# A change to a kernel

A Trainium2 kernel in raw Bass. Each change is traced through the code before it is run; then its result is given, and at the end why.

## The inputs

From the reference program:

~~~python
kernel_name = 'mk_seq_postln_d2_jaxref_r8_5b15f9'
~~~

The reference program's inputs, by name, type and shape:

~~~text
L0_attn_x: float32 [1, 1024, 512]
L0_attn_w_attn: float32 [1536, 512]
L0_attn_w_proj: float32 [512, 512]
L0_attn_adapter_wte: float32 [10, 512]
L0_attn_gating: float32 [1]
L0_ffn_Wq: float32 [64, 512]
L0_ffn_Wr: float32 [48, 64]
L0_ffn_aux_keys: float32 [128, 64]
L0_ffn_aux_values: float32 [128, 512]
L0_ffn_Wvd: float32 [32, 512]
L0_ffn_Wvu: float32 [512, 32]
L0_ffn_Wu1: float32 [128, 512]
L0_ffn_bu1: float32 [128]
L0_ffn_Wu2: float32 [1, 128]
L0_ffn_bu2: float32 [1]
L0_ffn_gate_w1: float32 []
L0_ffn_gate_bias: float32 []
L0_ffn_log_rel: float32 [128]
L1_attn_Wq: float32 [512, 512]
L1_attn_Wk: float32 [512, 128]
L1_attn_Wv: float32 [512, 128]
L1_attn_Wo: float32 [512, 512]
L1_ffn_gate_w: float32 [1376, 512]
L1_ffn_up_w: float32 [1376, 512]
L1_ffn_down_w: float32 [512, 1376]
L1_ffn_gate_scale: float32 []
L1_ffn_up_scale: float32 []
L1_ffn_down_scale: float32 []
~~~

## The kernel

This version passes the check below. Parts that the changes do not touch are left out, as marked.

~~~python
from contextlib import ExitStack
import numpy as np
import concourse.bass as bass
from concourse import mybir
F32 = mybir.dt.float32
BF16 = mybir.dt.bfloat16
ALU = mybir.AluOpType
ACT = mybir.ActivationFunctionType
AX = mybir.AxisListType.X
P = 128
T, C = 1024, 512
H, D = 32, 16
NT = T // P
KC = C // P
CH = T // 512
R = 4
NG = H // R
KV1 = 8
NPART = 3
PAIRS = [(0, 0), (1, 0), (2, 0), (0, 1), (1, 1), (0, 2)]
KS = len(PAIRS) * D
KM = KS + NPART
VW = 32
ADP = 10
HPT = P // D
BOT, RDIM, NSLOT, VB, HU = 64, 48, 128, 32, 128
INTER = 1376
NI = -(-INTER // P)
# ... lines 29 to 36 stand in the diff
    assert offset % 4 == 0 and (n * size) % 4 == 0
    ap = arena[0:parts, offset // 4:offset // 4 + n * size // 4]
    if dtype != F32:
        ap = ap.bitcast(dtype)
    if len(dims) > 1:
        names = "abcd"[:len(dims)]
        ap = ap.rearrange(f"p ({' '.join(names)}) -> p {' '.join(names)}",
                          **{k: int(v) for k, v in zip(names, dims)})
    return ap
class Chain:
    def __init__(self, engine, semaphore):
        self.engine, self.semaphore, self.count = engine, semaphore, 0
    def __call__(self, instruction):
        self.count += 1
        instruction.then_inc(self.semaphore, 1)
        self.engine.wait_ge(self.semaphore, self.count)
def build(nc, d, out):
    with ExitStack() as stack:
        def sb(name, shape, dtype=F32):
            return stack.enter_context(nc.sbuf_tensor(name, shape, dtype))
        x_tok = sb("x_tok", [P, NT, C])
        xT = sb("xT", [P, KC, T])
        v_tok = sb("v_tok", [P, NT, C])
        ident = sb("ident", [P, P])
        ident_b = sb("ident_b", [P, P], BF16)
        maskb = sb("maskb", [P, P], BF16)
        arena_o = sb("arena_o", [P, 8192])
        arena_s = sb("arena_s", [P, 12288])
        arena_p = sb("arena_p", [P, 4096])
        v_grp = sb("v_grp", [P, 2, NT, R, VW])
        arena_w = sb("arena_w", [P, 6144])
        arena_f = sb("arena_f", [P, 4096])
        small = sb("small", [P, 2600])
        psum = stack.enter_context(nc.psum_tensor("psum", [P, 8, 512], F32))
        q_parts = [nc.dram_tensor(f"q_parts{n}", [H, NPART, D, T], BF16, kind="Internal").ap()
                   for n in range(2)]
        k_parts = [nc.dram_tensor(f"k_parts{n}", [h, NPART, D, T], BF16, kind="Internal").ap()
                   for n, h in ((0, H), (1, KV1))]
        wq_b = view(small, 0, [KC, BOT])
        wr_b = view(small, 1024, [RDIM], parts=BOT)
        akey_b = view(small, 1216, [NSLOT], parts=BOT)
        av_b = view(small, 1728, [KC, NSLOT])
        wvd_b = view(small, 3776, [KC, VB])
        wvu_b = view(small, 4288, [C], parts=VB)
        wu1_b = view(small, 6336, [KC, HU])
        wu2_b = view(small, 8384, [1])
        bu1_b = view(small, 8388, [1])
        logrel_b = view(small, 8392, [NSLOT])
        scal = view(small, 8904, [7])
        bu2, gate_w1, gate_bias, gating, s_gate, s_up, s_down = (scal[:, n:n + 1] for n in range(7))
        ones = view(small, 8932, [P])
        eps = view(small, 9444, [1])
        load_and_project(nc, d, 0, dict(
            x_tok=x_tok, xT=xT, v_tok=v_tok, arena_o=arena_o, arena_p=arena_p, arena_w=arena_w,
            arena_f=arena_f, ident=ident, ident_b=ident_b, maskb=maskb, psum=psum, v_grp=v_grp,
            arena_s=arena_s, q_parts=q_parts[0], k_parts=k_parts[0], ones=ones, eps=eps,
            small_loads=[
# ... lines 94 to 96 left out
                *[(scal[:, n:n + 1], d[k]) for n, k in enumerate(
# ... lines 98 to 100 left out
        attention(nc, 0, arena_o, arena_s, arena_p, v_tok, v_grp, ident_b, maskb,
                  q_parts[0], k_parts[0], psum)
        finish_attention(nc, 0, d, x_tok, xT, v_tok, arena_o, arena_s, arena_w,
# ... lines 104 to 107 left out
        load_and_project(nc, d, 1, dict(
            x_tok=x_tok, xT=xT, v_tok=v_tok, arena_o=arena_o, arena_p=arena_p, arena_w=arena_w,
            arena_f=arena_f, ident=ident, ident_b=ident_b, maskb=maskb, psum=psum, v_grp=v_grp,
            arena_s=arena_s, q_parts=q_parts[1], k_parts=k_parts[1], ones=ones, eps=eps, small_loads=[]))
        attention(nc, 1, arena_o, arena_s, arena_p, v_tok, v_grp, ident_b, maskb,
                  q_parts[1], k_parts[1], psum)
        finish_attention(nc, 1, d, x_tok, xT, v_tok, arena_o, arena_s, arena_w,
                         view(arena_w, 12288, [KC, C]), ident, eps, psum)
        swiglu(nc, d, x_tok, xT, arena_o, arena_s, arena_f, s_gate, s_up, s_down, eps, psum, out)
class Phase:
# ... lines 118 to 122 left out
    def sem(self, name):
        self.sems.append(self.nc.alloc_semaphore(f"{self.name}_{name}"))
        return self.sems[-1]
    def block(self):
        return self.stack.enter_context(self.nc.Block())
    def __exit__(self, *what):
        self.stack.__exit__(*what)
        if self.recycle and what[0] is None:
            self.nc.clear_and_free_semaphores(self.sems)
            self.nc.all_engine_barrier()
def load_and_project(nc, d, layer, m):
    nk = 4 if layer == 0 else 1
    n_out = C + nk * P + (C if layer == 0 else P)
    vw = C if layer == 0 else P
    w = view(m["arena_w"], 0, [KC, n_out])
    cos = view(m["arena_p"], 0, [T])
    sin = view(m["arena_p"], 4096, [T])
    parts = view(m["arena_p"], 8192, [2, NPART, 512], BF16)
    rot = view(m["arena_p"], 8192 + 6144, [P])
    q_rot = view(m["arena_o"], 0, [KC, T])
# ... lines 143 to 146 left out
    psum, xT, v_tok = m["psum"], m["xT"], m["v_tok"]
    units = [("q", t, c) for t in range(KC) for c in range(CH)] \
        + [("k", t, c) for t in range(nk) for c in range(CH)]
# ... lines 150 to 153 left out
    with Phase(nc, f"proj{layer}") as ph:
# ... lines 155 to 163 left out
        def _(sp):
            n_loads = 0
            if layer == 0:
                for k in range(KC):
                    sp.dma_start(xT[:, k, :], d["xT"][P * k:P * k + P, :]).then_inc(loaded, 16)
                    sp.dma_start(w[:, k, :], d["w0"][P * k:P * k + P, :]).then_inc(loaded, 16)
                    n_loads += 2
            sp.dma_start(rot, d["rot"]).then_inc(tables, 16)
            sp.dma_start(cos, d[f"cos{layer}"]).then_inc(tables, 16)
            sp.dma_start(sin, d[f"sin{layer}"]).then_inc(tables, 16)
            if layer == 0:
                n_aux = 0
                for dst, src in ((m["ident"][:, :], d["ident"]),
                                 (view(m["arena_f"], 0, [KC, C]), d["wo0"].rearrange("(k p) n -> p k n", p=P)),
                                 *m["small_loads"]):
                    if len(dst.shape) == 3 and len(src.shape) == 2:
                        src = src.rearrange("p (k n) -> p k n", k=KC)
                    sp.dma_start(dst, src).then_inc(aux_loaded, 16)
                    n_aux += 1
            for n, (kind, t, c) in enumerate(units):
                sp.wait_ge(lo_ready, n + 1)
                dest = m["q_parts"] if kind == "q" else m["k_parts"]
                for j in range(NPART):
                    sp.dma_start(dest[HPT * t:HPT * t + HPT, j, :, 512 * c:512 * c + 512],
                                 parts[:, n % 2, j, :]).then_inc(stored[n % 2], 16)
            for side in range(2):
                sp.wait_ge(stored[side], 16 * NPART * (n_units // 2))
            if layer == 0:
                sp.wait_ge(aux_loaded, 16 * n_aux)
        @block.tensor
        def _(pe):
            if layer == 0:
# ... lines 196 to 204 left out
            for n, (kind, t, c) in enumerate(units):
                if n >= 2:
                    pe.wait_ge(raw_ready, n - 1)
                col = (0 if kind == "q" else C) + P * t
                for k in range(KC):
                    last = pe.matmul(psum[:, n % 2, :], w[:, k, col:col + P],
# ... lines 211 to 223 left out
        def _(act):
            def high(n):
                act.wait_ge(sum_ready, n + 1)
                if n >= 2:
                    act.wait_ge(stored[n % 2], 16 * NPART * (n // 2))
                act.copy(parts[:, n % 2, 0, :], rotated(n)).then_inc(hi_ready, 1)
            for n in range(n_units):
# ... lines 231 to 234 left out
                act.copy(raw[:, n % 2, :], psum[:, n % 2, :]).then_inc(raw_ready, 1)
# ... lines 236 to 238 left out
            for t in range(NT):
                act.wait_ge(v_ready, t + 1)
                act.copy(v_tok[:, t, 0:vw], psum[:, 4 + t % 2, 0:vw]).then_inc(v_copied, 1)
        @block.vector
        def _(dve):
# ... lines 244 to 250 left out
            for n, (kind, t, c) in enumerate(units):
# ... lines 252 to 260 left out
        def _(pool):
            if layer == 0:
                pool.memset(m["v_grp"][:, :, :, :, D:VW], 1.0).then_inc(consts, 1)
                pool.memset(m["ones"], 1.0).then_inc(consts, 1)
                pool.memset(m["eps"], EPS).then_inc(consts, 1)
                pool.memset(m["maskb"][:, :], 0.0).then_inc(consts, 1)
                pool.memset(m["ident_b"][:, :], 0.0).then_inc(consts, 1)
                pool.wait_ge(consts, 5)
                pool.affine_select(out=m["maskb"][:, :], in_=m["maskb"][:, :], compare_op=ALU.is_ge,
                                   fill=-BIG, base=0, pattern=[[-1, P]], channel_multiplier=1)\
                    .then_inc(consts, 1)
                pool.affine_select(out=m["ident_b"][:, :], in_=m["ident_b"][:, :],
                                   compare_op=ALU.not_equal, fill=1.0, base=0, pattern=[[-1, P]],
# ... lines 274 to 276 left out
            for n, (kind, t, c) in enumerate(units):
# ... lines 278 to 293 left out
def adapter(nc, d, y_ad, arena_o, arena_w, arena_f, ident, gating, psum):
    q_rot = view(arena_o, 0, [KC, T])
    w = view(arena_w, 0, [KC, 3 * C])
    AW = HPT * ADP
    HT = NT // 2
# ... lines 299 to 303 left out
    mx = view(arena_f, 12864, [HT, H])
# ... lines 305 to 307 left out
    def heads(a):
        return a.rearrange("p t (h a) -> p t h a", a=ADP)
    with Phase(nc, "adapter") as ph:
        loaded, chain_s = ph.sem("loaded"), ph.sem("chain")
        kv_ready, bd_ready = ph.sem("kv_ready"), ph.sem("bd_ready")
        scores_ready, shifted, exped, prob_ready = (ph.sem(n) for n in
                                                    ("scores_ready", "shifted", "exped", "prob_ready"))
# ... lines 315 to 318 left out
        def _(sp):
            sp.dma_start(a_rep, d["a_repT"].rearrange("(k p) n -> p k n", p=P)).then_inc(loaded, 16)
            sp.dma_start(hm_k, d["hm_k"]).then_inc(loaded, 16)
            sp.dma_start(hm_v, d["hm_v"]).then_inc(loaded, 16)
            sp.wait_ge(loaded, 48)
        @block.tensor
        def _(pe):
# ... lines 326 to 335 left out
            for half in range(2):
# ... lines 337 to 343 left out
                last.then_inc(scores_ready, 1)
# ... lines 345 to 361 left out
        def _(act):
            for half in range(2):
# ... lines 364 to 367 left out
                for i in range(HT):
                    n = HT * half + i
                    act.wait_ge(pT_ready, n + 1)
                    if n >= 2:
                        act.wait_ge(y_ready, n - 1)
                    act.copy(pT[:, n % 2, :, :], psum[0:AW, 4 + n % 2, :].rearrange(
                        "p (t q) -> p t q", q=P)).then_inc(pT_copied, 1)
                    act.wait_ge(y_ready, n + 1)
                    act.copy(y_ad[:, n, :], psum[:, 6 + n % 2, :]).then_inc(y_copied, 1)
        @block.vector
        def _(dve):
            link = Chain(dve, chain_s)
            dve.wait_ge(kv_ready, 1)
            dve.wait_ge(loaded, 48)
            link(dve.tensor_tensor(
                ak_bd.rearrange("p t (h a) -> p t h a", a=ADP),
                psum[:, 6, 0:KC * ADP].rearrange("p (t o a) -> p t o a", o=1, a=ADP)
                .broadcast_to([P, KC, HPT, ADP]),
                hm_k.rearrange("p (t h a) -> p t h a", t=1, a=1).broadcast_to([P, KC, HPT, ADP]),
                ALU.mult))
            dve.tensor_tensor(
                av_bd.rearrange("p t (h f) -> p t h f", f=D),
                psum[0:AW, 7, :].rearrange("p (t h f) -> p t h f", h=HPT, f=D),
                hm_v.rearrange("p (t h f) -> p t h f", t=1, f=1).broadcast_to([AW, KC, HPT, D]),
                ALU.mult).then_inc(bd_ready, 1)
            for half in range(2):
                dve.wait_ge(scores_ready, half + 1)
                if half:
                    dve.wait_ge(exped, 1)
                ps = heads(psum[:, 0:HT, 0:H * ADP])
                wide = [P, HT, H, ADP]
                link(dve.tensor_reduce(mx, ps, AX, ALU.max))
                dve.tensor_tensor(heads(sc), ps, mx.rearrange("p t (h o) -> p t h o", o=1)
                                  .broadcast_to(wide), ALU.subtract).then_inc(shifted, 1)
                dve.wait_ge(exped, half + 1)
                dve.wait_ge(shifted, half + 1)
                link(dve.tensor_reduce(mx, heads(prob), AX, ALU.add))
                link(dve.reciprocal(mx, mx))
                link(dve.tensor_scalar(mx, mx, gating, None, ALU.mult))
                dve.tensor_tensor(heads(prob), heads(prob), mx.rearrange("p t (h o) -> p t h o", o=1)
                                  .broadcast_to(wide), ALU.mult).then_inc(prob_ready, 1)
def attention(nc, layer, arena_o, arena_s, arena_p, v_tok, v_grp, ident_b, maskb,
              q_parts, k_parts, psum):
    kr = R if layer == 0 else 1
    scale = float(D) ** -0.5
    q_st = view(arena_s, 0, [2, CH, R * 512], BF16)
    k_max = view(arena_s, 16384, [2, R * T], BF16)
    k_exp = view(arena_s, 32768, [2, R * T], BF16)
    pr = view(arena_p, 0, [NP_RING, 2, 512])
    o_raw = view(arena_o, 0, [NG, T])
    with Phase(nc, f"att{layer}", recycle=layer == 0) as ph, ExitStack() as own:
        mx = own.enter_context(nc.sbuf_tensor(f"mx{layer}", [P, CH, R * 4], F32))
        md = own.enter_context(nc.sbuf_tensor(f"md{layer}", [P, R * 4], F32))
        mst = own.enter_context(nc.sbuf_tensor(f"mst{layer}", [P, 2, NPART, R * 4], BF16))
        mT = own.enter_context(nc.sbuf_tensor(f"mT{layer}", [NPART * R * 4, 2, P], BF16))
        q_loaded = [[ph.sem(f"q_loaded{s}{c}") for c in range(CH)] for s in range(2)]
        max_loaded = [[ph.sem(f"max_loaded{s}{c}") for c in range(CH)] for s in range(2)]
# ... lines 425 to 455 stand in the diff
        def _(sp):
            def load_q(g, s, c):
                for j0, n in ((0, 3), (3, 2), (5, 1)):
                    sp.dma_start(
                        q_st[D * j0:D * (j0 + n), s, c, :].rearrange("p (h t) -> p h t", h=R),
                        q_parts[bass.ds(R * g, R), 0:n, :, 512 * c:512 * c + 512]
                        .rearrange("h j d t -> j d h t")).then_inc(q_loaded[s][c], 16)
            def load_k(g, s, dst, sem):
                for j, (_, kp) in enumerate(PAIRS):
                    sp.dma_start(
# ... lines 466 to 677 stand in the diff
            pool.memset(k_exp[KS:KM, 0, :], -1.0).then_inc(rows, 1)
# ... lines 679 to 703 stand in the diff
                                               channel_multiplier=-1).then_inc(masked, 1)
                        if c == 0 and not (last and a == 1):
                            load_v(g + 1, 1 - a)
            pairs(pool, body)
def norm_stats(dve, link, src, stats):
    link(dve.bn_stats(stats[:, 0:6], src))
    return dve.bn_aggr(stats[:, 6:8], stats[:, 0:6])
def norm_root(act, stats, eps):
    return act.activation(stats[:, 8:9], stats[:, 7:8], ACT.Sqrt, bias=eps)
def norm_apply(dve, link, dst, src, stats):
    link(dve.reciprocal(stats[:, 8:9], stats[:, 8:9]))
    return dve.tensor_scalar(dst, src, stats[:, 6:7], stats[:, 8:9], ALU.subtract, ALU.mult)
def finish_attention(nc, layer, d, x_tok, xT, v_tok, arena_o, arena_s, arena_w, w_out, ident, eps, psum):
    o_raw = view(arena_o, 0, [NG, T])
    y = view(arena_s, 0, [2, C])
    yT = view(arena_s, 4096, [2, KC, P])
    h = view(arena_s, 8192, [2, C])
    rec = view(arena_s, 12288, [H])
    stats = view(arena_s, 12416, [2, 9])
    with Phase(nc, f"fin{layer}") as ph:
        x_loaded, chain_s = ph.sem("x_loaded"), ph.sem("chain")
        oT_ready, y_ready, yT_ready, yT_copied = (ph.sem(n) for n in
                                                  ("oT_ready", "y_ready", "yT_ready", "yT_copied"))
        z_ready, x_ready, xT_ready, xT_copied = (ph.sem(n) for n in
                                                 ("z_ready", "x_ready", "xT_ready", "xT_copied"))
        z_added, var_ready, dev_ready = ph.sem("z_added"), ph.sem("var_ready"), ph.sem("dev_ready")
        block = ph.block()
        @block.sync
        def _(sp):
            if layer == 0:
                sp.dma_start(v_tok[:, :, :], d["x"].rearrange("(t p) c -> p t c", p=P))\
                    .then_inc(x_loaded, 16)
                w_next = view(arena_w, 0, [KC, C + 2 * P])
                sp.dma_start(w_next, d["w1"].rearrange("(k p) n -> p k n", p=P)).then_inc(x_loaded, 16)
                sp.dma_start(view(arena_w, 12288, [KC, C]), d["wo1"].rearrange("(k p) n -> p k n", p=P))\
                    .then_inc(x_loaded, 16)
                sp.wait_ge(x_loaded, 48)
        @block.tensor
        def _(pe):
            for s in range(NT + 4):
                if s < NT:
                    t = s
                    if t >= 2:
                        pe.wait_ge(y_ready, t - 1)
                    for g in range(NG):
                        last = pe.transpose(psum[:, 2 * (t % 2) + g // 4, P * (g % 4):P * (g % 4) + P],
                                            o_raw[:, g, P * t:P * t + P], ident[:, :])
                    last.then_inc(oT_ready, 1)
                if 0 <= s - 1 < NT:
                    t = s - 1
                    pe.wait_ge(y_ready, t + 1)
                    if t >= 1:
                        pe.wait_ge(yT_copied, t)
                    for k in range(KC):
                        last = pe.transpose(psum[:, 4, P * k:P * k + P],
# ... lines 759 to 779 left out
        def _(act):
            for s in range(NT + 4):
                if 0 <= s - 1 < NT:
# ... lines 783 to 786 left out
                    act.copy(yT[:, t % 2, :, :], psum[:, 4, :].rearrange("p (k q) -> p k q", q=P))\
# ... lines 788 to 792 left out
                if 0 <= s - 4 < NT:
                    t = s - 4
                    act.wait_ge(xT_ready, t + 1)
                    act.copy(xT[:, :, P * t:P * t + P], psum[:, 6, :].rearrange("p (k q) -> p k q", q=P))\
                        .then_inc(xT_copied, 1)
        @block.vector
        def _(dve):
            link = Chain(dve, chain_s)
            if layer == 0:
                dve.wait_ge(x_loaded, 48)
            for s in range(NT + 3):
                if s < NT:
# ... lines 805 to 811 left out
                    link(dve.reciprocal(rec, o[:, :, D]))
                    out_y = y[:, t % 2, :].rearrange("p (h f) -> p h f", f=D)
                    mul = dve.tensor_tensor(out_y, o[:, :, 0:D], rec.rearrange("p (h o) -> p h o", o=1)
                                            .broadcast_to([P, H, D]), ALU.mult)
                    if layer == 0:
# ... lines 817 to 819 left out
                if 0 <= s - 2 < NT:
# ... lines 821 to 825 left out
                    res = v_tok[:, t, :] if layer == 0 else x_tok[:, t, :]
# ... lines 827 to 834 left out
def lookup(nc, d, x_tok, xT, arena_o, arena_s, ident, ones, eps, psum, wq, wr, akey, av, wvd, wvu,
           wu1, wu2, bu1, logrel, bu2, gate_w1, gate_bias):
    hid = view(arena_o, 0, [T])
    query = view(arena_o, 4096, [T], parts=BOT)
    rq = view(arena_o, 8192, [T], parts=RDIM)
    rs = view(arena_o, 12288, [NT, NSLOT])
    at = view(arena_o, 16384, [NT, NSLOT])
    rest = view(arena_o, 20480, [NT, NSLOT])
    wT = view(arena_o, 24576, [T])
# ... lines 844 to 856 left out
    with Phase(nc, "lookup") as ph:
# ... lines 858 to 872 left out
        def _(pe):
            for c in range(CH):
# ... lines 875 to 878 left out
            for c in range(CH):
# ... lines 880 to 891 left out
            for c in range(CH):
# ... lines 893 to 910 left out
            for t in range(NT):
                last = pe.transpose(psum[:, t // 4, P * (t % 4):P * (t % 4) + P], at[:, t, :], ident[:, :])
# ... lines 913 to 931 left out
        def _(act):
            for c in range(CH):
# ... lines 934 to 936 left out
            for c in range(CH):
                act.wait_ge(qh_ready, 3 + c)
                act.copy(query[:, 512 * c:512 * c + 512], psum[0:BOT, 2 + c, :]).then_inc(qh_copied, 1)
            act.wait_ge(pre, 1)
            act.copy(rk, psum[0:RDIM, 4, 0:NSLOT]).then_inc(pre_copied, 1)
            act.copy(dn, psum[0:VB, 5, 0:NSLOT]).then_inc(pre_copied, 1)
            act.wait_ge(pre, 2)
            act.copy(vals, psum[:, 6, :]).then_inc(pre_copied, 1)
            act.wait_ge(qh_ready, 5)
            act.copy(rq.rearrange("p (c t) -> p c t", c=CH), psum[0:RDIM, 4:6, :]).then_inc(qh_copied, 1)
# ... lines 947 to 953 left out
            act.activation(at, rest, ACT.Exp).then_inc(exped, 1)
            act.wait_ge(wT_ready, 1)
            act.copy(wT.rearrange("p (c t) -> p c t", c=CH), psum[:, 0:2, :]).then_inc(wT_copied, 1)
            act.wait_ge(gate_ready, 1)
            for s in range(NT + 3):
# ... lines 959 to 969 left out
                if s >= 3:
                    t = s - 3
                    act.wait_ge(xT_ready, t + 1)
                    act.copy(xT[:, :, P * t:P * t + P], psum[:, 6 + t % 2, :]
                             .rearrange("p (k q) -> p k q", q=P)).then_inc(xT_copied, 1)
        @block.vector
        def _(dve):
# ... lines 977 to 982 left out
            dve.tensor_reduce(lvs, lv, AX, ALU.add).then_inc(lvs_ready, 1)
            dve.wait_ge(mean_ready, 1)
            link(dve.tensor_scalar(lvs, psum[:, 5, 0:1], 1.0 / T, 1e-6, ALU.mult, ALU.add))
# ... lines 986 to 1004 left out
            dve.scalar_tensor_tensor(out=at, in0=ps[1], scalar=last_exp, in1=lr,
# ... lines 1006 to 1013 left out
            link(dve.scalar_tensor_tensor(out=at, in0=rs, scalar=-BIG, in1=at,
                                          op0=ALU.mult, op1=ALU.add))
            link(dve.tensor_reduce(mxs, at, AX, ALU.max))
            dve.tensor_tensor(rest, at, mxs.rearrange("p (t o) -> p t o", o=1)
                              .broadcast_to([P, NT, NSLOT]), ALU.subtract).then_inc(shifted, 1)
            dve.wait_ge(exped, 1)
            link(dve.tensor_reduce(sums, at, AX, ALU.add))
# ... lines 1021 to 1036 left out
def swiglu(nc, d, x_tok, xT, arena_o, arena_s, arena_f, s_gate, s_up, s_down, eps, psum, out):
# ... lines 1038 to 1041 left out
    inter = view(arena_s, 0, [NI, T])
    stats = view(arena_s, NI * T * 4, [2, 9])
    with Phase(nc, "swiglu") as ph:
# ... lines 1045 to 1052 left out
        def _(sp):
            for i in range(NI):
                if i >= 4:
                    sp.wait_ge(gu_ready, 2 * (i - 4) + 2)
                sp.dma_start(w_in[:, i % 4, :, :, :], d["w_in"][i]
                             .rearrange("p (u k n) -> p u k n", u=2, k=KC)).then_inc(w_loaded[i % 4], 16)
                if i == 3:
                    sp.dma_start(w_down[:, 0:NI - 1, :], d["w_down"][0:P * (NI - 1), :]
                                 .rearrange("(i p) n -> p i n", p=P)).then_inc(wd_loaded, 16)
                    sp.dma_start(w_down[0:rows[-1], NI - 1, :], d["w_down"][P * (NI - 1):, :])\
                        .then_inc(wd_loaded, 16)
            for t in range(NT):
                sp.wait_ge(x_ready, t + 1)
                sp.dma_start(out[P * t:P * t + P, :], x_tok[:, t, :]).then_inc(stored, 16)
            sp.wait_ge(stored, 16 * NT)
        @block.tensor
        def _(pe):
            for i in range(NI):
                pe.wait_ge(w_loaded[i % 4], 16 * (i // 4 + 1))
                for c in range(CH):
                    n = CH * i + c
# ... lines 1074 to 1083 left out
            pe.wait_ge(inter_ready, CH * NI)
# ... lines 1085 to 1092 left out
        def _(act):
            for i in range(NI):
                for c in range(CH):
                    n = CH * i + c
# ... lines 1097 to 1105 left out
        def _(dve):
            link = Chain(dve, chain_s)
            for i in range(NI):
                for c in range(CH):
                    n = CH * i + c
# ... lines 1111 to 1127 left out
def _rope(base):
    theta = (1.0 / np.float32(base) ** (np.arange(0, D, 2, dtype=np.float32) / np.float32(D))).astype(np.float32)
    angle = np.outer(np.arange(T, dtype=np.float32), theta).astype(np.float32)
    angle = np.concatenate([angle, angle], axis=1).T
    return (np.tile(np.cos(angle), (HPT, 1)).astype(np.float32),
            np.tile(np.sin(angle), (HPT, 1)).astype(np.float32))
def _constants():
# ... lines 1135 to 1137 left out
    for h in range(HPT):
        for i in range(D // 2):
            rot[D * h + D // 2 + i, D * h + i] = -1.0
            rot[D * h + i, D * h + D // 2 + i] = 1.0
    eye = np.eye(P, dtype=np.float32)
    hm_k = (np.arange(P)[:, None] // D == np.arange(HPT)[None]).astype(np.float32)
    hm_v = (np.arange(HPT * ADP)[:, None] // ADP == np.arange(HPT)[None]).astype(np.float32)
    return dict(cos0=cos0, sin0=sin0, cos1=cos1, sin1=sin1, rot=rot, ident=eye, hm_k=hm_k, hm_v=hm_v)
def kernel(**inputs):
# ... lines 1147 to 1150 left out
    col = lambda v: np.broadcast_to(np.asarray(v).reshape(1, -1), (P, np.asarray(v).size)).copy()
    w_in = np.zeros((NI, P, 2, KC, P), np.float32)
    for u, name in enumerate(["L1_ffn_gate_w", "L1_ffn_up_w"]):
        wT = a[name].T.reshape(KC, P, INTER)
# ... lines 1155 to 1158 left out
    d = dict(
        x=x0, xT=x0.T, w0=a["L0_attn_w_attn"].T, wo0=a["L0_attn_w_proj"].T,
        a_repT=np.tile(a["L0_attn_adapter_wte"].T, (1, HPT)), gating=col(a["L0_attn_gating"]),
        f_wqT=tiles(a["L0_ffn_Wq"].T), f_wrT=a["L0_ffn_Wr"].T, f_akeyT=a["L0_ffn_aux_keys"].T,
        f_avT=tiles(a["L0_ffn_aux_values"].T), f_wvdT=tiles(a["L0_ffn_Wvd"].T),
        f_wvuT=a["L0_ffn_Wvu"].T, f_wu1T=tiles(a["L0_ffn_Wu1"].T), f_wu2T=a["L0_ffn_Wu2"].T,
        f_bu1=a["L0_ffn_bu1"].reshape(HU, 1), f_logrel=col(a["L0_ffn_log_rel"]),
        f_bu2=col(a["L0_ffn_bu2"]), f_gate_w1=col(a["L0_ffn_gate_w1"]),
        f_gate_bias=col(a["L0_ffn_gate_bias"]),
        w1=np.concatenate([a["L1_attn_Wq"], a["L1_attn_Wk"], a["L1_attn_Wv"]], axis=1),
        wo1=a["L1_attn_Wo"], w_in=w_in.reshape(NI, P, -1), w_down=a["L1_ffn_down_w"].T,
        s_gate=col(a["L1_ffn_gate_scale"]), s_up=col(a["L1_ffn_up_scale"]),
        s_down=col(a["L1_ffn_down_scale"]), **_constants())
    nc = bacc.Bacc("TRN2", target_bir_lowering=False, num_devices=1)
    arrays, aps = {}, {}
    for name, v in d.items():
        v = np.ascontiguousarray(v)
        arrays[f"in_{name}"] = v
        aps[name] = nc.dram_tensor(f"in_{name}", v.shape, mybir.dt.from_np(v.dtype),
                                   kind="ExternalInput").ap()
    out = nc.dram_tensor("out", [T, C], F32, kind="ExternalOutput").ap()
    build(nc, aps, out)
    r = run(nc, [arrays], core_ids=[0])
    return np.asarray(r.results[0]["out"]).reshape(1, T, C)
~~~

## The check

Each version is built for the chip and then run in the instruction-level simulator with its race detector on. The run must end, and the outputs must be finite and agree with the reference within bounds. A version can fail by a data race, a semaphore race, a deadlock, NaN or inf, wrong values, a read of memory that it has not written, or a refusal by the build. The simulator fills memory that was never written with NaN and refuses most reads of bytes that still belong to an earlier tile.

## Change 1, to the kernel above

~~~diff
--- before.py
+++ after.py
@@ -29,8 +29,6 @@
 EPS = 1e-5
 BIG = 1e30
 NP_RING = 4
-S2_RING = 2
-AHEAD = 2
 def view(arena, offset, dims, dtype=F32, parts=P):
     n = int(np.prod(dims))
     size = 4 if dtype == F32 else 2
@@ -425,31 +423,43 @@
         km_loaded = [ph.sem(f"km_loaded{s}") for s in range(2)]
         ke_loaded = [ph.sem(f"ke_loaded{s}") for s in range(2)]
         qk_ready, qk_taken = ph.sem("qk_ready"), ph.sem("qk_taken")
-        max_ready, maxT_ready, maxT_copied = ph.sem("max_ready"), ph.sem("maxT_ready"), ph.sem("maxT_copied")
+        max_ready, dve_link = ph.sem("max_ready"), ph.sem("dve_link")
         scores_ready, exp_ready = ph.sem("scores_ready"), ph.sem("exp_ready")
         masked, pv_done = ph.sem("masked"), ph.sem("pv_done")
         o_copied, vg_ready, rows = ph.sem("o_copied"), ph.sem("vg_ready"), ph.sem("rows")
-        dve_link, passed = ph.sem("dve_link"), ph.sem("passed")
+        passed_pe, passed_pool = ph.sem("passed_pe"), ph.sem("passed_pool")
         block = ph.block()
-        n_blocks = [2 * 4 * (c + 1) for c in range(CH)]
-        BG = sum(n_blocks)
-        first_block = [0, n_blocks[0]]
-        n_pieces = [4 * R * (c + 1) for c in range(CH)]
-        PG = sum(n_pieces)
-        first_piece = [0, n_pieces[0]]
+        n_tiles = [4 * (c + 1) for c in range(CH)]
+        first_half = [0, 2 * n_tiles[0]]
+        BG = 2 * sum(n_tiles)
         DG = 2 * 4 * CH
-        LINKS = 4
-        assert BG % NP_RING == 0 and BG % S2_RING == 0 and PG % 2 == 0
-        def piece(c, j):
-            per = c + 1
-            i, r, kc = j // (R * per), j // per % R, j % per
-            return i, r, kc, (512 if kc < c else P * (i + 1))
-        def shape(c, b):
-            kt, hp = b // 2, b % 2
-            return kt, hp, max(0, P * kt - 512 * c)
+        assert BG % NP_RING == 0
+        def pieces(c):
+            out = []
+            for i in range(4):
+                for kc in range(c):
+                    out += [(i, (r,), kc, 512) for r in range(R)]
+                heads = [(0, 1), (2, 3)] if i < 2 else [(r,) for r in range(R)]
+                out += [(i, hs, c, P * (i + 1)) for hs in heads]
+            return out
+        def entries(c, with_pieces=True, with_t=True):
+            out = list(pieces(c)) if with_pieces else []
+            if with_t:
+                out.insert(min(2, len(out)), "T")
+            return out
+        RING = (4, 5, 7)
+        first0 = len(entries(0, with_t=False))
+        start = first0 + len(entries(1))
+        n_entries = [len(entries(c)) for c in range(CH)]
+        EG = sum(n_entries)
+        assert EG % len(RING) == 0
+        def first_entry(g, c):
+            at = start + (n_entries[0] if c else 0)
+            return EG * g + at, at
+        def first_column(c, kt):
+            return max(0, P * kt - 512 * c)
         def pairs(engine, body):
-            body(0, False)
-            with engine.Fori(1, NG // 2 - 1) as pair:
+            with engine.Fori(0, NG // 2 - 1) as pair:
                 body(pair, False)
             body(NG // 2 - 1, True)
         @block.sync
@@ -466,212 +476,214 @@
                         dst[D * j:D * j + D, s, 0:kr * T].rearrange("p (h t) -> p h t", h=kr),
                         k_parts[bass.ds(kr * g, kr), kp, :, :].rearrange("h d t -> d h t"))\
                         .then_inc(sem[s], 16)
-            def load_max(unit, s, c):
-                sp.wait_ge(maxT_copied, unit + 1)
+            def load_max(entry, s, c):
+                sp.wait_ge(qk_taken, entry + 1)
                 for j in range(NPART):
                     sp.dma_start(q_st[KS + j:KS + j + 1, s, c, :].rearrange("p (i t) -> p i t", t=P),
-                                 mT[R * 4 * j:R * 4 * (j + 1), c, :])\
-                        .then_inc(max_loaded[s][c], 16)
+                                 mT[R * 4 * j:R * 4 * (j + 1), c, :]).then_inc(max_loaded[s][c], 16)
             load_q(0, 0, 0)
             load_k(0, 0, k_max, km_loaded)
             load_q(0, 0, 1)
             load_k(0, 0, k_exp, ke_loaded)
             load_q(1, 1, 0)
             load_k(1, 1, k_max, km_loaded)
-            load_max(0, 0, 0)
+            load_max(first0 + 2, 0, 0)
             def body(pair, last):
                 for a in range(2):
                     g = 2 * pair + a
-                    load_max(2 * g + 1, a, 1)
-                    if last and a == 1:
+                    alone = last and a == 1
+                    load_max(first_entry(g, 0)[0] + (0 if alone else 2), a, 1)
+                    if alone:
                         break
-                    if not (isinstance(pair, int) and g == 0):
-                        sp.wait_ge(scores_ready, BG * g)
+                    sp.wait_ge(scores_ready, BG * g + 1)
                     load_q(g + 1, 1 - a, 1)
                     load_k(g + 1, 1 - a, k_exp, ke_loaded)
-                    load_max(2 * g + 2, 1 - a, 0)
+                    load_max(first_entry(g, 1)[0] + 2, 1 - a, 0)
                     if last:
                         continue
-                    sp.wait_ge(scores_ready, BG * g + n_blocks[0])
+                    sp.wait_ge(scores_ready, BG * g + first_half[1])
                     load_q(g + 2, a, 0)
-                    sp.wait_ge(qk_ready, PG * g + PG)
+                    sp.wait_ge(qk_ready, first_entry(g, 0)[0])
                     load_k(g + 2, a, k_max, km_loaded)
             pairs(sp, body)
         @block.tensor
         def _(pe):
-            def max_piece(pair, s, c, j):
-                G = 2 * pair + s
-                i, r, kc, width = piece(c, j)
-                n = first_piece[c] + j
-                if j == 0:
+            def entry(number, at, what, pair, s, c, first):
+                if at >= len(RING):
+                    pe.wait_ge(qk_taken, number - len(RING) + 1)
+                bank = RING[at % len(RING)]
+                if what == "T":
+                    tc = 1 - c
+                    pe.wait_ge(max_ready, 2 * (2 * pair + s) + c)
+                    pe.sem_inc(passed_pe, 1)
+                    pe.transpose(psum[0:NPART * R * 4, bank, 0:P // 2].bitcast(BF16),
+                                 mst[:, tc, :, :].rearrange("p j i -> p (j i)"), ident_b[:, :])\
+                        .then_inc(qk_ready, 1)
+                    return
+                i, heads, kc, width = what
+                if first:
                     pe.wait_ge(q_loaded[s][c], 48 * pair + 48)
                     if c == 0:
                         pe.wait_ge(km_loaded[s], 96 * pair + 96)
-                if not (isinstance(G, int) and PG * G + n < 2):
-                    pe.wait_ge(qk_taken, PG * G + n - 1)
-                bank = psum[:, 4 + n % 2, :]
-                kh = r if layer == 0 else 0
-                diagonal = kc == c
-                last = pe.matmul(bank[:, 0:width], q_st[0:KS, s, c, 512 * r + P * i:512 * r + P * i + P],
-                                 k_max[0:KS, s, T * kh + 512 * kc:T * kh + 512 * kc + width],
-                                 start=True, stop=not diagonal)
-                if diagonal:
-                    last = pe.matmul(bank[:, width - P:width], ident_b[:, :], maskb[:, :],
-                                     start=False, stop=True)
+                for n, r in enumerate(heads):
+                    kh = r if layer == 0 else 0
+                    last = pe.matmul(psum[:, bank, width * n:width * n + width],
+                                     q_st[0:KS, s, c, 512 * r + P * i:512 * r + P * i + P],
+                                     k_max[0:KS, s, T * kh + 512 * kc:T * kh + 512 * kc + width],
+                                     start=True, stop=kc < c)
+                    if kc == c:
+                        last = pe.matmul(psum[:, bank, width * (n + 1) - P:width * (n + 1)],
+                                         ident_b[:, :], maskb[:, :], start=False, stop=True)
                 last.then_inc(qk_ready, 1)
-            def max_transpose(unit, c):
-                pe.wait_ge(max_ready, unit + 1)
-                if not (isinstance(unit, int) and unit == 0):
-                    pe.wait_ge(maxT_copied, unit)
-                pe.sem_inc(passed, 1)
-                pe.transpose(psum[0:NPART * R * 4, 7, 0:P // 2].bitcast(BF16),
-                             mst[:, c, :, :].rearrange("p j i -> p (j i)"), ident_b[:, :])\
-                    .then_inc(maxT_ready, 1)
-            def scores(pair, s, c, b):
-                g = 2 * pair + s
-                kt, hp, o = shape(c, b)
-                n = first_block[c] + b
-                if b == 0:
+            def scores(pair, s, c, kt, hp):
+                n = first_half[c] + 2 * kt + hp
+                o = first_column(c, kt)
+                if kt == 0 and hp == 0:
                     pe.wait_ge(max_loaded[s][c], 48 * pair + 48)
                     if c == 0:
                         pe.wait_ge(ke_loaded[s], 96 * pair + 96)
-                if not (isinstance(g, int) and BG * g + n < S2_RING):
-                    pe.wait_ge(exp_ready, BG * g + n - S2_RING + 1)
+                if not (isinstance(pair, int) and pair == 0 and n < 2):
+                    pe.wait_ge(exp_ready, BG * (2 * pair + s) + n - 1)
                 for h in range(2):
                     r = 2 * hp + h
                     kh = r if layer == 0 else 0
-                    last = pe.matmul(psum[:, 2 * (n % S2_RING) + h, o:512],
+                    last = pe.matmul(psum[:, 2 * hp + h, o:512],
                                      k_exp[0:KM, s, T * kh + P * kt:T * kh + P * kt + P],
                                      q_st[0:KM, s, c, 512 * r + o:512 * r + 512],
                                      start=True, stop=True)
                 last.then_inc(scores_ready, 1)
-            def values(g, s, c, b):
-                kt, hp, o = shape(c, b)
-                n = first_block[c] + b
+            def values(pair, s, c, kt):
+                g = 2 * pair + s
+                n = first_half[c] + 2 * kt
+                o = first_column(c, kt)
                 if kt >= 4 * c:
-                    pe.wait_ge(masked, DG * g + b + 1)
+                    pe.wait_ge(masked, DG * g + 2 * kt + 2)
                 else:
-                    pe.wait_ge(exp_ready, BG * g + n + 1)
-                if b == 0:
+                    pe.wait_ge(exp_ready, BG * g + n + 2)
+                if kt == 0:
                     if c == 0:
                         pe.wait_ge(vg_ready, g + 1)
-                    if not (isinstance(g, int) and 2 * g + c == 0):
-                        pe.wait_ge(o_copied, 2 * g + c)
-                for h in range(2):
-                    r = 2 * hp + h
+                    pe.wait_ge(o_copied, 2 * g + c + 1)
+                for r in range(R):
                     last = pe.matmul(psum[32 * r:32 * r + VW, 6, o:512],
                                      v_grp[:, s, kt, r if layer == 0 else 0, :],
-                                     pr[:, n % NP_RING, h, o:512],
+                                     pr[:, (n + r // 2) % NP_RING, r % 2, o:512],
                                      start=kt == 0, stop=kt == 4 * c + 3, tile_position=(0, 32 * r))
-                last.then_inc(pv_done, 1)
+                last.then_inc(pv_done, 2)
+            pe.sem_inc(pv_done, NP_RING)
             pe.wait_ge(rows, 2)
-            for j in range(n_pieces[0]):
-                max_piece(0, 0, 0, j)
-            max_transpose(0, 0)
-            for j in range(n_pieces[1]):
-                max_piece(0, 0, 1, j)
-            for b in range(AHEAD):
-                scores(0, 0, 0, b)
+            for n, what in enumerate(entries(0, with_t=False)):
+                entry(n, n, what, 0, 0, 0, n == 0)
+            for n, what in enumerate(entries(1)):
+                entry(first0 + n, first0 + n, what, 0, 0, 1, n == 0)
+            scores(0, 0, 0, 0, 0)
+            scores(0, 0, 0, 0, 1)
             def body(pair, last):
                 for a in range(2):
-                    g = 2 * pair + a
-                    ahead = not (last and a == 1)
+                    alone = last and a == 1
                     nxt = (pair, 1) if a == 0 else (pair + 1, 0)
                     for c in range(CH):
-                        nb = n_blocks[c]
-                        for b in range(nb):
-                            if b + AHEAD < nb:
-                                scores(pair, a, c, b + AHEAD)
+                        todo = entries(c, not alone, not (alone and c == 1))
+                        number, at = first_entry(2 * pair + a, c)
+                        done = [0, 0]
+                        def slot():
+                            done[0] += 1
+                            while done[1] < len(todo) * done[0] // (4 * n_tiles[c]):
+                                entry(number + done[1], at + done[1], todo[done[1]], *nxt, c,
+                                      done[1] == 0)
+                                done[1] += 1
+                        for kt in range(n_tiles[c]):
+                            if kt + 1 < n_tiles[c]:
+                                ahead = (pair, a, c, kt + 1)
                             elif c == 0:
-                                scores(pair, a, 1, b + AHEAD - nb)
-                            elif ahead:
-                                scores(*nxt, 0, b + AHEAD - nb)
-                            if ahead:
-                                for j in (2 * b, 2 * b + 1):
-                                    max_piece(*nxt, c, j)
-                            values(g, a, c, b)
-                            if b == 3:
-                                if c == 0:
-                                    max_transpose(2 * g + 1, 1)
-                                elif ahead:
-                                    max_transpose(2 * g + 2, 0)
+                                ahead = (pair, a, 1, 0)
+                            else:
+                                ahead = None if alone else (*nxt, 0, 0)
+                            for hp in range(2):
+                                if ahead:
+                                    scores(*ahead, hp)
+                                slot()
+                            slot()
+                            values(pair, a, c, kt)
+                            slot()
             pairs(pe, body)
         @block.scalar
         def _(act):
             def exp(g, c, b):
-                kt, hp, o = shape(c, b)
-                n = first_block[c] + b
+                n = first_half[c] + b
+                o = first_column(c, b // 2)
                 act.wait_ge(scores_ready, BG * g + n + 1)
-                if not (isinstance(g, int) and BG * g + n < NP_RING):
-                    act.wait_ge(pv_done, BG * g + n - NP_RING + 1)
+                act.wait_ge(pv_done, BG * g + n + 1)
                 act.activation(pr[:, n % NP_RING, :, o:512],
-                               psum[:, 2 * (n % S2_RING):2 * (n % S2_RING) + 2, o:512],
+                               psum[:, 2 * (b % 2):2 * (b % 2) + 2, o:512],
                                ACT.Exp, scale=scale).then_inc(exp_ready, 1)
             def copy_o(g, c):
-                act.wait_ge(pv_done, BG * g + first_block[c] + n_blocks[c])
-                act.copy(o_raw[:, bass.ds(g, 1), 512 * c:512 * c + 512] if not isinstance(g, int)
-                         else o_raw[:, g, 512 * c:512 * c + 512], psum[:, 6, :]).then_inc(o_copied, 1)
-            def copy_max(unit, c):
-                act.wait_ge(maxT_ready, unit + 1)
-                act.copy(mT[:, c, :], psum[0:NPART * R * 4, 7, 0:P // 2].bitcast(BF16))\
-                    .then_inc(maxT_copied, 1)
-            copy_max(0, 0)
+                act.wait_ge(pv_done, NP_RING + BG * g + first_half[c] + 2 * n_tiles[c])
+                act.copy(o_raw[:, bass.ds(g, 1), 512 * c:512 * c + 512], psum[:, 6, :])\
+                    .then_inc(o_copied, 1)
+            act.sem_inc(o_copied, 1)
+            exp(0, 0, 0)
             def body(pair, last):
                 for a in range(2):
                     g = 2 * pair + a
-                    for c in range(CH):
-                        for b in range(n_blocks[c]):
-                            exp(g, c, b)
-                            if b == 0:
-                                if c == 1:
-                                    copy_o(g, 0)
-                                elif not (isinstance(g, int) and g == 0):
-                                    copy_o(g - 1, 1)
-                            if b == 5:
-                                if c == 0:
-                                    copy_max(2 * g + 1, 1)
-                                elif not (last and a == 1):
-                                    copy_max(2 * g + 2, 0)
-                if last:
-                    copy_o(NG - 1, 1)
+                    for b in range(1, 2 * n_tiles[0]):
+                        exp(g, 0, b)
+                    exp(g, 1, 0)
+                    copy_o(g, 0)
+                    for b in range(1, 2 * n_tiles[1]):
+                        exp(g, 1, b)
+                    if not (last and a == 1):
+                        exp(g + 1, 0, 0)
+                    copy_o(g, 1)
             pairs(act, body)
         @block.vector
         def _(dve):
-            def maxima(G, c):
-                for j in range(n_pieces[c]):
-                    i, r, kc, width = piece(c, j)
-                    n = first_piece[c] + j
-                    dve.wait_ge(qk_ready, PG * G + n + 1)
-                    if j == 0 and not (isinstance(G, int) and G == 0 and c == 0):
+            LINKS = [3, 4]
+            def unit(number, at, todo, G, c):
+                for n, what in enumerate(todo):
+                    bank = RING[(at + n) % len(RING)]
+                    dve.wait_ge(qk_ready, number + n + 1)
+                    if what == "T":
+                        dve.tensor_copy(mT[:, 1 - c, :],
+                                        psum[0:NPART * R * 4, bank, 0:P // 2].bitcast(BF16))\
+                            .then_inc(qk_taken, 1)
+                        continue
+                    i, heads, kc, width = what
+                    if n == 0 and not (isinstance(G, int) and G == 0 and c == 0):
                         dve.wait_ge(max_ready, 2 * G + c)
-                    dve.tensor_reduce(mx[:, kc, 4 * r + i:4 * r + i + 1], psum[:, 4 + n % 2, 0:width],
-                                      AX, ALU.max).then_inc(qk_taken, 1)
-                at = LINKS * (2 * G + c)
-                dve.wait_ge(qk_taken, PG * G + first_piece[c] + n_pieces[c])
+                    src = psum[:, bank, 0:width * len(heads)]
+                    if len(heads) > 1:
+                        src = src.rearrange("p (h k) -> p h k", h=len(heads))
+                    col = 4 * heads[0] + i
+                    dve.tensor_reduce(mx[:, kc, col:col + 4 * len(heads) - 3:4], src, AX, ALU.max)\
+                        .then_inc(qk_taken, 1)
+                if len(todo) == 1:
+                    return
+                base = sum(LINKS) * G + (LINKS[0] if c else 0)
+                dve.wait_ge(qk_taken, number + len(todo))
                 if c == 1:
                     dve.tensor_tensor(mx[:, 0, :], mx[:, 0, :], mx[:, 1, :], ALU.max)\
                         .then_inc(dve_link, 1)
-                else:
-                    dve.sem_inc(dve_link, 1)
-                dve.wait_ge(dve_link, at + 1)
-                if not (isinstance(G, int) and G == 0):
-                    dve.wait_ge(maxT_ready, 2 * G + c - 1)
+                    dve.wait_ge(dve_link, base + 1)
+                    base = base + 1
                 dve.tensor_copy(mst[:, c, 0, :], mx[:, 0, :]).then_inc(dve_link, 1)
-                dve.wait_ge(dve_link, at + 2)
+                dve.wait_ge(dve_link, base + 1)
                 dve.tensor_tensor(md[:, :], mx[:, 0, :], mst[:, c, 0, :], ALU.subtract)\
                     .then_inc(dve_link, 1)
-                dve.wait_ge(dve_link, at + 3)
+                dve.wait_ge(dve_link, base + 2)
                 dve.tensor_copy(mst[:, c, 1, :], md[:, :]).then_inc(dve_link, 1)
-                dve.wait_ge(dve_link, at + 4)
+                dve.wait_ge(dve_link, base + 3)
                 dve.tensor_tensor(mst[:, c, 2, :], md[:, :], mst[:, c, 1, :], ALU.subtract)\
                     .then_inc(max_ready, 1)
-            maxima(0, 0)
-            maxima(0, 1)
+            unit(0, 0, entries(0, with_t=False), 0, 0)
+            unit(first0, first0, entries(1), 0, 1)
             def body(pair, last):
                 for a in range(2):
-                    if not (last and a == 1):
-                        for c in range(CH):
-                            maxima(2 * pair + a + 1, c)
+                    alone = last and a == 1
+                    for c in range(CH):
+                        if not (alone and c == 1):
+                            unit(*first_entry(2 * pair + a, c), entries(c, not alone),
+                                 2 * pair + a + 1, c)
             pairs(dve, body)
         @block.gpsimd
         def _(pool):
@@ -679,25 +691,23 @@
             pool.memset(k_exp[KS:KM, 1, :], -1.0).then_inc(rows, 1)
             vgw = kr * D
             def load_v(g, s):
-                if not (isinstance(g, int) and g < 2):
-                    pool.wait_ge(pv_done, BG * g - BG)
-                src = v_tok[:, :, bass.ds(vgw * g, vgw)] if not isinstance(g, int) \
-                    else v_tok[:, :, vgw * g:vgw * g + vgw]
+                pool.wait_ge(pv_done, NP_RING + BG * g - BG)
                 pool.tensor_copy(v_grp[:, s, :, 0:kr, 0:D],
-                                 src.rearrange("p t (r f) -> p t r f", f=D)).then_inc(vg_ready, 1)
+                                 v_tok[:, :, bass.ds(vgw * g, vgw)]
+                                 .rearrange("p t (r f) -> p t r f", f=D)).then_inc(vg_ready, 1)
             pool.wait_ge(rows, 2)
-            load_v(0, 0)
+            pool.tensor_copy(v_grp[:, 0, :, 0:kr, 0:D],
+                             v_tok[:, :, 0:vgw].rearrange("p t (r f) -> p t r f", f=D))\
+                .then_inc(vg_ready, 1)
             def body(pair, last):
                 for a in range(2):
                     g = 2 * pair + a
                     for c in range(CH):
-                        for b in range(n_blocks[c]):
-                            kt, hp, o = shape(c, b)
-                            n = first_block[c] + b
-                            if kt < 4 * c:
-                                continue
+                        for b in range(8 * c, 8 * c + 8):
+                            n = first_half[c] + b
+                            o = first_column(c, b // 2)
                             pool.wait_ge(exp_ready, BG * g + n + 1)
-                            pool.sem_inc(passed, 1)
+                            pool.sem_inc(passed_pool, 1)
                             tri = pr[:, n % NP_RING, :, o:o + P]
                             pool.affine_select(out=tri, in_=tri, compare_op=ALU.is_ge, fill=0.0,
                                                base=0, pattern=[[0, 2], [1, P]],
~~~

### Trace

1. The hunks in order.
 - Constants: `S2_RING` and `AHEAD` go.
 - Setup: `maxT_ready`, `maxT_copied` and `passed` go; `passed_pe` and `passed_pool` arrive. Maxima become `entries` (pieces plus a "T") on PSUM banks `RING = (4, 5, 7)`. `pairs` loops from 0.
 - SP: `load_max` waits on `qk_taken`; the other waits are renumbered.
 - PE: `entry` replaces `max_piece` and `max_transpose`; `values` handles one whole kt on bank 6; `slot()` paces the entries.
 - ACT: the loop around `exp` and `copy_o` is rewritten, `copy_max` goes, and `pv_done` and `o_copied` get starting credits.
 - DVE: `unit` copies `mT` and reduces into strided `mx` columns; `LINKS = [3, 4]`.
 - Pool: `load_v` has a renumbered wait and uses `bass.ds` throughout.

2. Numbers. NG = 8, `n_tiles` = [4, 8], `first_half` = [0, 8], BG = 24, DG = 16. `pieces(0)` has 2+2+4+4 = 12 and `pieces(1)` has 6+6+8+8 = 28. With T: 13 and 29, so EG = 42, a multiple of 3. `first0` = 12, `start` = 41, `first_entry(g,0)` = 42g+41 and `first_entry(g,1)` = 42g+54. The prelude uses entries 0 to 40, so body numbering continues without a gap, and the bank chosen from `at` agrees with the bank of the running number.

3. Can a ring bank be overwritten before it is read? `pe.wait_ge(qk_taken, number - len(RING) + 1)` makes entry 3 wait for one taken entry and entry 43 for 41. Each DVE reduce or copy raises `qk_taken` by 1, in entry order. This closes.

4. Two heads share one bank when i < 2. Does the second start flag spoil the first head? The Trainium skill's PSUM page says that the first matmul's flag clears bits, not data, across the bank and its quadrants. Head r finishes its mask matmul before head r+1 starts, and their columns are disjoint (0:128 and 128:256, or 0:256 and 256:512). Both results stay. The two-head reduce writes `mx[:, kc, col:col+5:4]`, which is columns col and col+4, matching the 4r+i layout.

5. DVE links. For c=0, base = 7G with three increments, then `max_ready`. For c=1, base = 7G+3 with four increments. For G=0 the values are 1, 2, 3, then 4, 5, 6, 7; G=1 continues from 7. `dve.wait_ge(qk_taken, number + len(todo))` is 12, 41, 54 and so on. A later unit's first reduce waits for `max_ready` at 2G+c, so `mx` and `md` are free. This closes.

6. `mst` and `mT`. The prelude T is entry 14 and waits for `max_ready` 1, the result of unit (0,0). In the body, the c=0 T waits for 2(g+1), which is unit (g,1), and the c=1 T waits for unit (g+1,0). `mT[:, 0, :]` is rewritten at a T that PE issues after scores that waited on `max_loaded` for its old contents; DVE's `qk_ready` wait carries that order. Index 1 behaves the same one group later. These close.

7. PE and ACT. The credit `pe.sem_inc(pv_done, NP_RING)` gives 4, and each `values` adds 2. Half n waits for n+1: halves 0 to 3 pass on the credit, and half 4 needs 5, which the first `values` meets with 6 after reading slots 0 and 1. `copy_o(g,0)` for g=0 waits for 4+8 = 12, four `values`. `exp(g+1,0,0)` for g=0 waits for 25, met at 26 after eleven `values`. The next bank 6 start waits for `o_copied` 2g+c+1, with one credit. Scores half n waits for exp of n-2, on the matching banks 2(n%2). No cycle shows here.

8. Pool. Masks count 16 per group. `values` waits for 16g+2kt+2, which is 8 at c=0, kt=3 and 16 at c=1, kt=7. `load_v(g+1)` waits for 4+24g, the end of group g-1, the last reader of that slot. These close.

9. SP in a first and a middle trip. At g=0, `load_max(43, 0, 1)` waits for `qk_taken` 44. Entries 41 and 42 need q and k of group 1, loaded before the loop, and the T at 43 stands behind them. Next, `scores_ready` 1 releases the remaining loads for group 1: q for c=1, and `k_exp`. `load_k(g+2, a, k_max)` waits for `qk_ready` 42g+41, after both units that read that slot. Does the T come early enough for c=1's first scores? With 13 entries and 16 slots, `len(todo) * done[0] // 16` is 3 at slot 4, so T is issued at the end of kt=0. `scores(pair, a, 1, 0, 0)` comes at kt=3. The load can finish in between. This closes for groups 0 to 6.

10. The last group: pair=3, a=1, g=7, `alone` true. Here `todo = entries(c, not alone, ...)` with c=0 is only ["T"], length 1. The pacing test becomes `done[1] < 1 * done[0] // 16`. That is 0 for done = 1 to 15, so the T is issued only at slot 16, the final `slot()` of kt=3, after `values(pair, a, 0, 3)`.

11. What does PE meet before slot 16? Tiles kt = 0, 1 and 2 use slots 1 to 12. At kt=3, `elif c == 0: ahead = (pair, a, 1, 0)`, and the first act for hp=0 is `scores(*ahead, hp)`, before slot 13. That call has kt=0 and hp=0, so it executes `pe.wait_ge(max_loaded[s][c], 48 * pair + 48)` on `max_loaded[1][1]` with value 192.

12. Who raises that semaphore to 192? Only `load_max(..., 1, 1)`, 48 per call, for g = 1, 3, 5 and 7. Three calls give 144. The fourth is `load_max(first_entry(g, 0)[0] + (0 if alone else 2), a, 1)`, with entry 42·7+41 = 335. It executes `sp.wait_ge(qk_taken, 336)` before its DMAs.

13. Can `qk_taken` reach 336 another way? Entries 0 to 334 give 335. The 336th increment is DVE's `tensor_copy` of entry 335, which waits for `qk_ready` 336, raised by PE's T alone. That T stands behind the blocked `max_loaded` wait in PE's own stream. No other engine raises any of these semaphores. The cycle is PE on SP's DMA, SP on DVE, DVE on PE.

14. Can PE reorder out of it? The Trainium skill's TensorE page allows only LDWEIGHTS to be pulled ahead of matmuls, while matmuls stay in program order. The wait also precedes the transpose in the program, so the transpose is not reached.

15. The cycle is met in the static final body of the first `attention` call, layer 0, on every schedule. Steps 3 to 9 found no overwrite or miscounted semaphore before it. The increments of 2 and 4 on `pv_done` both come from PE in a fixed order, and no increment from another engine can meet those waits. Whether the builder objects to an increment other than 1 is not decided by the printed lines, so it ranks below the certain cycle. The forecast is a hang in the last group, with T paced one scores call too late.

Verdict before the run: it deadlocks (chance of passing: 3 in 100).

### Result

The version deadlocked.

~~~text
DeadlockException: Deadlock detected!
simulate(): machine quiescent with 6 timeline(s) still parked — deadlock:
  Core 0: SP waits for DVE, DVE waits for PE, PE waits for SP.
  The program has branches, so an instruction said to be still to come may never run.
  Core 0: SP is stuck at I-1182 (DMACopy, kernel.py:482): att0_qk_taken (Sem143) is 335 and must be >= 336. DVE I-3706 (TensorCopy, kernel.py:647) would add 1, but DVE is stuck at it.
  Core 0: DVE is stuck at I-3706 (TensorCopy, kernel.py:647): att0_qk_ready (Sem142) is 335 and must be >= 336. PE I-2531 (Matmult, kernel.py:519) would add 1, but comes 10 instructions after I-2517, where PE is stuck.
  Core 0: PE is stuck at I-2517 (EventSemaphore, just before kernel.py:550): att0_max_loaded11 (Sem137) is 144 and must be >= 192. SP I-1182 (DMACopy, kernel.py:482) would add 16, but SP is stuck at it; 2 more instructions would add to it.
  Core 0: ACT is stuck at I-3014 (EventSemaphore, just before kernel.py:617): att0_scores_ready (Sem146) is 176 and must be >= 177. PE I-2519 (Matmult, kernel.py:550) would add 1, but comes 2 instructions after I-2517, where PE is stuck; 15 more instructions would add to it.
  Core 0: PL is stuck at I-3987 (EventSemaphore, just before kernel.py:712): att0_exp_ready (Sem147) is 176 and must be >= 185. ACT I-3015 (Activation, kernel.py:617) would add 1, but comes 1 instruction after I-3014, where ACT is stuck; 15 more instructions would add to it.
~~~

## Trying a fix

Steps 10 to 13 found this cycle: PE stands at `att0_max_loaded11` 144 of 192, SP at `att0_qk_taken` 335 of 336, DVE at `att0_qk_ready` 335 of 336. The shortened `len(todo)` delays T. A repair must issue it before `scores(pair, a, 1, 0, 0)`, as the full list's pace does.

~~~diff
--- before.py
+++ after.py
@@ -589,5 +589,5 @@
                         def slot():
                             done[0] += 1
-                            while done[1] < len(todo) * done[0] // (4 * n_tiles[c]):
+                            while done[1] < min(len(todo), len(entries(c)) * done[0] // (4 * n_tiles[c])):
                                 entry(number + done[1], at + done[1], todo[done[1]], *nxt, c,
                                       done[1] == 0)
~~~

In group 7, 13 * 2 // 16 is 1, so T comes at slot 2, before slot 13. Its `max_ready` wait for 16 is met by `unit` (7, 1), whose pieces were all issued in group 6. Groups 0 to 6 keep their order, and `min` stops at one entry. The old `mT` index 1 was loaded before PE reached group 7. Remaining risk: a fault in the last group, in layer 1 or in the values, which the hang hid. Chance of passing: 88 in 100.

The patched version passed the check.

The run confirms that, with T issued at slot 2 of group 7, the wait of the c = 1 scores on `max_loaded` can be met; the patched version was not run on a chip. The patch cures the fault. In the other groups `len(todo)` equals `len(entries(c))`, so their order is unchanged, and no part of the change is given up. For c = 1 of the last group `todo` is empty, so `min` issues nothing and no second place needs mending.

## Why change 1 failed

An engine's stream must not hold an increment behind a wait that needs it; the code alone decides this. The Trainium skill's TensorE page keeps matmuls in program order, so a chip would hang too (not run). Before the change, `max_transpose(2 * g + 1, 1)` stood at b = 3, outside any `ahead` test, while the first c = 1 scores came at b = 6, in the last group as well.

The trace in hindsight. The forecast of a deadlock was right. Steps 10 to 13 decided it, and they hold. One phrase is loose: step 15 says that T is "one scores call too late", but at slot 16 it follows both `scores` calls of kt = 3 and the `values` call. Step 7's "No cycle shows here" concerned the ordinary `pv_done` and `o_copied` counts, which recount correctly (12 after four `values`, 26 after eleven). The patched version keeps the bank ring, the strided two-head reduce and the link counts of steps 3 to 5 unchanged, so the pass settles those doubts for the simulator only. No deciding step rested on left-out lines.

To carry over. When work is spread over slots by an integer division, recompute the slot of each item for every length that the list can have, here also the last group's single T, and check that it still precedes, on its own engine, any wait whose increment depends on it.
